# A change to a kernel

A Trainium2 kernel in raw Bass. Each change is traced through the code before it is run; then its result is given, and at the end why.

## The inputs

From the reference program:

~~~python
kernel_name = 'mk_seq_postln_d1_jaxref_r8_41ce86'
_drawn_inputs = setup_inputs
def setup_inputs(seed: int=0):
    np.random.seed(seed)
    _w = jnp.asarray
    def _L0_attn_setup():
        import jax, jax.numpy as jnp
        import numpy as np
        HEADS = 16
        DIM_HEAD = 64
        B, T, C = (4, 256, 128)
        def apply_rope(x):
            d = x.shape[-1]
            seq_len = x.shape[1]
            inv_freq = 1.0 / 10000.0 ** (jnp.arange(0, d, 2, dtype=jnp.float32) / d)
            pos = jnp.arange(seq_len, dtype=jnp.float32)
            ang = pos[:, None] * inv_freq[None, :]
            sin = jnp.sin(ang)[None]
            cos = jnp.cos(ang)[None]
            x1, x2 = (x[..., 0::2], x[..., 1::2])
            rot = jnp.stack([x1 * cos - x2 * sin, x1 * sin + x2 * cos], axis=-1)
            return rot.reshape(x.shape)
        key = jax.random.key(seed)
        ks = jax.random.split(key, 6)
        inner = HEADS * DIM_HEAD
        w = 0.02
        return {'x': jax.random.normal(ks[0], (B, T, C), dtype=jnp.float32), 'Wq': jax.random.normal(ks[1], (C, inner), dtype=jnp.float32) * w, 'Wk': jax.random.normal(ks[2], (C, inner), dtype=jnp.float32) * w, 'Wv': jax.random.normal(ks[3], (C, inner), dtype=jnp.float32) * w, 'Wo': jax.random.normal(ks[4], (inner, C), dtype=jnp.float32) * w, 'bo': jnp.zeros((C,), dtype=jnp.float32)}
    _L0_attn_in = _L0_attn_setup()
    def _L0_ffn_setup():
        import jax, jax.numpy as jnp
        import numpy as np
        B, S, H, E, K, I = (4, 256, 128, 8, 2, 512)
        GATE_EPS = 1e-06
        LN_EPS = 1e-05
        key = jax.random.key(seed)
        k0, k1, k2, k3 = jax.random.split(key, 4)
        x = jax.random.normal(k0, (B, S, H), jnp.float32)
        gate_w = jax.random.normal(k1, (E, H), jnp.float32) * np.float32(np.sqrt(2.0 / (H + E)))
        expert_bias = jnp.zeros((E,), jnp.float32)
        w_up = jax.random.normal(k2, (E, I, H), jnp.float32) * np.float32(np.sqrt(2.0 / (H + I)))
        w_down = jax.random.normal(k3, (E, H, I), jnp.float32) * np.float32(np.sqrt(2.0 / (H + I)))
        return {'x': x, 'gate_w': gate_w, 'expert_bias': expert_bias, 'w_up': w_up, 'w_down': w_down}
    _L0_ffn_in = _L0_ffn_setup()
    _d = {'L0_attn_x': _L0_attn_in['x'], 'L0_attn_Wq': _L0_attn_in['Wq'], 'L0_attn_Wk': _L0_attn_in['Wk'], 'L0_attn_Wv': _L0_attn_in['Wv'], 'L0_attn_Wo': _L0_attn_in['Wo'], 'L0_attn_bo': _L0_attn_in['bo'], 'L0_ffn_gate_w': _L0_ffn_in['gate_w'], 'L0_ffn_expert_bias': _L0_ffn_in['expert_bias'], 'L0_ffn_w_up': _L0_ffn_in['w_up'], 'L0_ffn_w_down': _L0_ffn_in['w_down']}
    _x0 = _d['L0_attn_x']
    _d['L0_attn_x'] = jax.random.normal(jax.random.fold_in(jax.random.key(seed), 1), (8, 512, 128), dtype=_x0.dtype)
    del _x0
    return _d
def setup_inputs(seed=0):
    import zlib
    import numpy as np
    out = dict(_drawn_inputs(seed))
    spreads = {'L0_attn_bo': (0.0, 0.1), 'L0_ffn_expert_bias': (0.0, 0.1)}
    factors = {'L0_attn_Wq': 8.0, 'L0_attn_Wk': 8.0}
    for name, (base, spread) in spreads.items():
        noise = np.random.default_rng([zlib.crc32(name.encode()), seed]).standard_normal(out[name].shape)
        drawn = base * np.exp(spread * noise) if base else spread * noise
        out[name] = jnp.asarray(drawn.astype(out[name].dtype))
    for name, factor in factors.items():
        out[name] = (out[name] * factor).astype(out[name].dtype)
    return out
~~~

## The kernel

This version passes the check below. Parts that the changes do not touch are left out, as marked.

~~~python
import concourse.bass as bass
from concourse import mybir
from contextlib import ExitStack
F32 = mybir.dt.float32
ALU = mybir.AluOpType
ACT = mybir.ActivationFunctionType
AX = mybir.AxisListType
P = 128
B, T, C = 8, 512, 128
D = 64
HEADS = 16
PAIRS = HEADS // 2
E, I = 8, 512
QB = T // P
NT = B * QB
IB = I // P
UNITS = B * PAIRS
BLK = 2 * QB
LAG = 3
K = 2
TILES = (B * T * K + E * (P - 1)) // P + 1
TILES += -TILES % 4
REGION = B * T + P
SPARE = E * REGION
Y0 = TILES * P
ROW = C + 2
XT = 4
LN_EPS = 1e-5
ROUTE = 26
POOL_SET = 16
MAGIC = 1.5 * 2.0 ** 23
I32 = mybir.dt.int32
GATE_EPS = 1e-6
NEG = -3.0e38
HUGE = 3.0e38
def build_block(nc, xT_h, x_h, wqkv_h, wo_h, bo_h, cos_h, sin_h, gate_h, ebias_h, wup_h, wdown_h, xrows, yrows, out_h):
    ctx = ExitStack()
    with ctx:
        def sb(name, shape, dtype=F32):
            return ctx.enter_context(nc.sbuf_tensor(name, shape, dtype))
        def ps(name):
            return ctx.enter_context(nc.psum_tensor(name, [P, 512], F32))
        def sem(name):
            return ctx.enter_context(nc.semaphore(name))
        ident = sb("ident", [P, P])
        causal = sb("causal", [P, T])
        cos_t = sb("cos_t", [P, T])
# ... lines 48 to 63 left out
        xs = [sb(f"xs{i}", [P, T]) for i in range(2)]
        wqkv = [sb(f"wqkv{i}", [P, 3 * P]) for i in range(2)]
        wo = [sb(f"wo{i}", [P, C]) for i in range(2)]
        qT = [sb(f"qT{i}", [P, T]) for i in range(2)]
        kM = [sb(f"kM{i}", [P, 2, T]) for i in range(2)]
        V = [sb(f"V{i}", [P, QB, P]) for i in range(2)]
        PT = [sb(f"PT{i}", [P, 2, QB, T]) for i in range(2)]
        OT = [sb(f"OT{i}", [P, T]) for i in range(2)]
        Sm = [sb(f"Sm{i}", [P, T]) for i in range(2)]
        Pr = [sb(f"Pr{i}", [P, T]) for i in range(4)]
        q_cos, q_rot, k_cos, k_rot = (sb(n, [P, T]) for n in ("q_cos", "q_rot", "k_cos", "k_rot"))
        nmax = sb("nmax", [P, BLK])
        rsum = sb("rsum", [P, BLK])
        rinv = sb("rinv", [P, BLK])
        st = sb("st", [P, QB, 6])
        mv = sb("mv", [P, QB, 2])
# ... lines 80 to 105 left out
        y_row = [sb(f"y_row{i}", [P, 1], I32) for i in range(XT)]
        y_weight = [sb(f"y_weight{i}", [P, 1]) for i in range(XT)]
        st2 = sb("st2", [P, NT, 6])
        mv2 = sb("mv2", [P, 2, NT, 2])
        sd2 = sb("sd2", [P, 2, NT])
        rstd2 = sb("rstd2", [P, 2, NT])
        SB = [ps("SB0"), ps("SB1")]
        TB = [ps("TB0"), ps("TB1")]
        QP, KP = ps("QP"), ps("KP")
        OB, YB = ps("OB"), ps("YB")
        XB, HB, GB, FB = [QP, KP], SB, TB, [OB, YB]
        consts_in = sem("consts_in")
        x_in = sem("x_in")
        xw_in = [sem("xw_in0"), sem("xw_in1")]
        wo_in = [sem("wo_in0"), sem("wo_in1")]
        pool_set = sem("pool_set")
        q_proj, k_proj, v_proj = sem("q_proj"), sem("k_proj"), sem("v_proj")
        q_read, k_read = sem("q_read"), sem("k_read")
        q_mul, k_mul = sem("q_mul"), sem("k_mul")
        q_ready, k_ready, v_ready = sem("q_ready"), sem("k_ready"), sem("v_ready")
        scored = sem("scored")
        maxed = sem("maxed")
# ... lines 128 to 133 left out
        o_ready = sem("o_ready")
        y_done = sem("y_done")
        y_added = sem("y_added")
# ... lines 137 to 167 left out
        def x_tile(b, i):
            return x_acc[:, bass.ds(b * QB + i, 1), :].rearrange("p a c -> p (a c)")
        def y_buf(b):
            flat = PT[b // 4][:, :, :, :].rearrange("p h b q -> p (h b q)")
            n = QB * K * C
            return flat[:, (b % 4) * n:(b % 4 + 1) * n].rearrange("p (t c) -> p t c", t=QB)
        block = ctx.enter_context(nc.Block())
        def wait(eng, semaphore, count):
            if not isinstance(count, int) or count > 0:
                eng.wait_ge(semaphore, count)
        def attention_units(eng, emit, peeled=4):
            for n in range(2):
                emit(n, n, n, 0, n == 0, False)
            with eng.Fori(1, PAIRS // 2) as t:
                for n in range(2):
                    emit(2 * t + n, n, None, 0, False, False)
            with eng.Fori(1, B - 1) as b:
                for n in range(peeled):
                    emit(PAIRS * b + n, n % 2, n, b, False, False)
                if peeled < PAIRS:
                    with eng.Fori(peeled // 2, PAIRS // 2) as t:
                        for n in range(2):
                            emit(PAIRS * b + 2 * t + n, n, None, b, False, False)
            for n in range(PAIRS):
                emit(PAIRS * (B - 1) + n, n % 2, n, B - 1, False, n == PAIRS - 1)
        def tiles(eng, emit):
            for n in range(XT):
                emit(n, n, n == 0, False)
            with eng.Fori(1, TILES // XT - 1) as t:
                for n in range(XT):
                    emit(XT * t + n, n, False, False)
            for n in range(XT):
                emit(TILES - XT + n, n, False, n == XT - 1)
        @block.sync
        def _(sp):
            def load_xw(u, p):
                wait(sp, v_proj, u - 1)
                batch, pair = u // PAIRS, u % PAIRS
                sp.dma_start(xs[p][:, :], xT_h[:, bass.ds(batch * T, T)]).then_inc(xw_in[p], 16)
                sp.dma_start(wqkv[p][:, :], wqkv_h[bass.ds(pair, 1), :, :].rearrange("a c n -> c (a n)")).then_inc(xw_in[p], 16)
            def attention_loads(u, p, n, batch, first, last):
                if first:
                    load_xw(0, 0)
                    for dst, src in ((cos_t, cos_h), (sin_t, sin_h), (bo_t, bo_h), (gate_t, gate_h), (ebias_t, ebias_h)):
                        sp.dma_start(dst[:, :], src).then_inc(consts_in, 16)
                    sp.dma_start(x_acc[:, :, :], x_h.rearrange("(t p) c -> p t c", p=P)).then_inc(x_in, 16)
                    sp.dma_start(wup[:, :], wup_h).then_inc(w_in, 16)
                    sp.dma_start(wdown[:, :, :], wdown_h).then_inc(w_in, 16)
                    sp.wait_ge(pad_set, 1)
                    sp.dma_start(xrows[SPARE:SPARE + P, :], pad_row[:, :]).then_inc(spare_sent, 16)
                if not last:
                    load_xw(u + 1, 1 - p)
                wait(sp, y_done, u - 1)
                sp.dma_start(wo[p][:, :], wo_h[bass.ds((u % PAIRS) * P, P), :]).then_inc(wo_in[p], 16)
            attention_units(sp, attention_loads)
            sp.wait_ge(rows_sent, 16 * B * QB * K)
            sp.wait_ge(pads_sent, 16 * E)
            sp.wait_ge(spare_sent, 16)
            sp.wait_ge(tables_ready, 1)
            def tile_loads(t, s, first, last):
                wait(sp, x_tr, t - XT + 1)
                wait(sp, meta_taken, t - XT + 1)
                row = sp.value_load(tile_row[0:1, bass.ds(t, 1)], min_val=0, max_val=SPARE)
                sp.dma_start(xt[s][:, :], xrows[bass.ds(row, P), :]).then_inc(xt_in[s], 16)
            tiles(sp, tile_loads)
            for s in range(XT):
                sp.wait_ge(ys_sent[s], 16 * (TILES // XT))
            y_v = yrows[Y0:Y0 + B * T * K, :].rearrange("(t p k) c -> p t (k c)", p=P, k=K)
            for b in range(B):
                sp.dma_start(y_buf(b), y_v[:, QB * b:QB * b + QB, :]).then_inc(y_in[b], 16)
            out_v = out_h.rearrange("(t p) c -> p t c", p=P)
            for b in range(B):
                sp.wait_ge(out_ready, b + 1)
                sp.dma_start(out_v[:, QB * b:QB * b + QB, :], f_acc[:, QB * b:QB * b + QB, :]).then_inc(out_sent, 16)
            sp.wait_ge(out_sent, 16 * B)
        @block.gpsimd
        def _(pool):
            for p in range(2):
                nc.gpsimd.memset(kM[p][:, :, :], 0.0).then_inc(pool_set, 1)
            nc.gpsimd.memset(ident[:, :], 0.0).then_inc(pool_set, 1)
            nc.gpsimd.memset(causal[:, :], 0.0).then_inc(pool_set, 1)
            nc.gpsimd.iota(order[:, :], pattern=[[-1, E]], base=E, channel_multiplier=0,
                           allow_small_or_imprecise_dtypes=True).then_inc(pool_set, 1)
            nc.gpsimd.memset(pad_row[:, :], 0.0).then_inc(pad_set, 1)
            nc.gpsimd.memset(before_t[:, :], 1.0).then_inc(pool_set, 1)
            nc.gpsimd.memset(ones_t[:, :], 1.0).then_inc(pool_set, 1)
            for dst, pattern, base, step in (
# ... lines 255 to 257 left out
                nc.gpsimd.iota(dst, pattern=pattern, base=base, channel_multiplier=step,
                               allow_small_or_imprecise_dtypes=True).then_inc(pool_set, 1)
            pool.wait_ge(pool_set, 13)
            nc.gpsimd.affine_select(out=before_t[:, :], in_=before_t[:, :], compare_op=ALU.is_gt, fill=0.0,
# ... lines 262 to 267 left out
            def rotate(u, p):
                pool.wait_ge(q_read, u + 1)
                nc.gpsimd.tensor_tensor(q_rot[:, :], q_rot[:, :], sin_t[:, :], ALU.mult).then_inc(q_mul, 1)
                wait(pool, scored, BLK * (u - 1))
                pool.wait_ge(q_mul, u + 1)
                nc.gpsimd.tensor_tensor(qT[p][:, :], q_cos[:, :], q_rot[:, :], ALU.add).then_inc(q_ready, 1)
                pool.wait_ge(k_read, u + 1)
                nc.gpsimd.tensor_tensor(k_rot[:, :], k_rot[:, :], sin_t[:, :], ALU.mult).then_inc(k_mul, 1)
                pool.wait_ge(k_mul, u + 1)
                for h in range(2):
                    half = slice(D * h, D * h + D)
                    nc.gpsimd.tensor_tensor(kM[p][half, h, :], k_cos[half, :], k_rot[half, :], ALU.add).then_inc(k_ready, 1)
            def send_rows(b, choices):
                for i, k in choices:
                    nc.gpsimd.indirect_dma_start(
                        out=xrows, out_offset=bass.IndirectOffsetOnAxis(ap=slot[:, i, k:k + 1], axis=0),
                        in_=pay[:, i, k, :], in_offset=None).then_inc(rows_sent, 16)
            def rows_ready(b):
                pool.wait_ge(slots_ready, b + 1)
                pool.wait_ge(pay_ready, b + 1)
            def attention(u, p, n, batch, first, last):
                if n == 4 and not (isinstance(batch, int) and batch == 0):
                    rows_ready(batch - 1)
                if n is not None and (n == 0 or n > 4):
                    if not (isinstance(batch, int) and batch == 0):
                        wait(pool, rows_sent, 16 * (QB * K * (batch - 1) + K * max(n - 4, 0)))
                rotate(u, p)
                if n is not None and n >= 4 and not (isinstance(batch, int) and batch == 0):
                    pool.wait_ge(k_ready, 2 * u + 2)
                    pool.sem_inc(rows_turn, 1)
                    send_rows(batch - 1, [(n - 4, 0), (n - 4, 1)])
# ... lines 299 to 303 left out
            for e in range(E):
                nc.gpsimd.indirect_dma_start(
                    out=xrows, out_offset=bass.IndirectOffsetOnAxis(ap=pad_slot[:, e:e + 1], axis=0),
                    in_=pad_row[:, :], in_offset=None).then_inc(pads_sent, 16)
            def send_y(t, s, first, last):
                pool.wait_ge(y_ready, t + 1)
                pool.sem_inc(y_turn, 1)
                nc.gpsimd.indirect_dma_start(
                    out=yrows, out_offset=bass.IndirectOffsetOnAxis(ap=y_row[s][:, :], axis=0),
                    in_=ys[s][:, :], in_offset=None).then_inc(ys_sent[s], 16)
            tiles(pool, send_y)
        @block.tensor
        def _(pe):
            def project_qk(u, p):
                pe.wait_ge(xw_in[p], 32 * (u // 2 + 1))
                wait(pe, v_ready, u)
                nc.tensor.matmul(QP[:, :], wqkv[p][:, 0:P], xs[p][:, :], start=True, stop=True).then_inc(q_proj, 1)
                wait(pe, k_read, u)
                nc.tensor.matmul(KP[:, :], wqkv[p][:, P:2 * P], xs[p][:, :], start=True, stop=True).then_inc(k_proj, 1)
            def project_v(u, p):
                pe.wait_ge(q_read, u + 1)
                for kb in range(QB):
                    last = nc.tensor.matmul(QP[:, kb * P:kb * P + P], xs[p][:, kb * P:kb * P + P],
                                            wqkv[p][:, 2 * P:3 * P], start=True, stop=True)
                last.then_inc(v_proj, 1)
            def score(u, p, j):
                g, h, qb = BLK * u + j, j // QB, j % QB
                wait(pe, maxed, g - 1)
                nc.tensor.matmul(SB[j % 2][:, 0:(qb + 1) * P], qT[p][:, qb * P:qb * P + P], kM[p][:, h, 0:(qb + 1) * P],
                                 start=True, stop=True).then_inc(scored, 1)
            def transpose(u, p, j):
                g, qb = BLK * u + j, j % QB
                pe.wait_ge(normed, g + 1)
                wait(pe, pt_ready, g - 1)
                for kb in range(qb + 1):
                    last = nc.tensor.transpose(TB[j % 2][:, kb * P:kb * P + P], Pr[j % 4][:, kb * P:kb * P + P], ident[:, :])
                last.then_inc(transposed, 1)
            def attend(u, p):
                pe.wait_ge(pt_ready, BLK * (u + 1))
                pe.wait_ge(v_ready, u + 1)
                wait(pe, o_ready, u)
                for kb in range(QB):
                    for h in range(2):
                        last = nc.tensor.matmul(OB[D * h:D * h + D, kb * P:T], V[p][:, kb, D * h:D * h + D],
                                                PT[p][:, h, kb, kb * P:T], start=(kb == 0), stop=(kb == QB - 1))
                last.then_inc(pv_done, 1)
            def project_out(u, p):
                pe.wait_ge(wo_in[p], 16 * (u // 2 + 1))
                pe.wait_ge(o_ready, u + 1)
                wait(pe, y_added, u)
                for i in range(QB):
                    last = nc.tensor.matmul(YB[:, i * P:i * P + P], OT[p][:, i * P:i * P + P], wo[p][:, :],
                                            start=True, stop=True)
                last.then_inc(y_done, 1)
            def transpose_x1(b, outputs):
                pe.wait_ge(x1_ready, b + 1)
                pe.wait_ge(o_ready, outputs)
                for i in range(QB):
                    last = nc.tensor.transpose(OB[:, i * P:i * P + P], pay[:, i, 0, 0:C], ident[:, :])
                last.then_inc(x1_tr, 1)
            def logits(b):
                pe.wait_ge(x1T_ready, b + 1)
                for i in range(QB):
                    last = nc.tensor.matmul(OB[:, i * E:i * E + E], x1T[:, i * P:i * P + P], gate_t[:, :],
                                            start=True, stop=True)
                last.then_inc(logits_done, 1)
            def rank(b, outputs):
                pe.wait_ge(chosen, b + 1)
                pe.wait_ge(o_ready, outputs)
                flat = cc[:, :, :].rearrange("p n e -> p (n e)")
                nc.tensor.matmul(OB[:, 0:QB * E], before_t[:, :], flat, start=True, stop=True)
                nc.tensor.matmul(OB[:, QB * E:2 * QB * E], ones_t[:, :], flat, start=True, stop=True).then_inc(ranked, 1)
            def attention(u, p, n, batch, first, last):
                route = n is not None and not (isinstance(batch, int) and batch == 0)
                if first:
                    project_qk(0, 0)
                    project_v(0, 0)
                    pe.wait_ge(pool_set, POOL_SET)
                pe.wait_ge(q_ready, u + 1)
                pe.wait_ge(k_ready, 2 * u + 2)
                for j in range(BLK):
                    score(u, p, j)
                    if j >= LAG:
                        transpose(u, p, j - LAG)
                    elif not first:
                        transpose(u - 1, 1 - p, BLK + j - LAG)
                    if j == 2 and not last:
                        project_qk(u + 1, 1 - p)
                    if route and n == 2 and j == 1:
                        logits(batch - 1)
                    if j == 4 and not first:
                        if route and n == 2:
                            pe.wait_ge(gate_sub, batch)
                        if route and n == 3:
                            pe.wait_ge(slots_ready, batch)
                        attend(u - 1, 1 - p)
                    if j == 6 and not last:
                        project_v(u + 1, 1 - p)
                    if route and n == 1 and j == 6:
                        transpose_x1(batch - 1, u)
                    if route and n == 2 and j == 6:
                        rank(batch - 1, u)
                    if j == 7 and not first:
                        project_out(u - 1, 1 - p)
            attention_units(pe, attention)
            u = UNITS - 1
            for j in range(BLK - LAG, BLK):
                transpose(u, 1, j)
            attend(u, 1)
# ... lines 413 to 417 left out
            def transpose_x(t, s):
                p = s % 2
                pe.wait_ge(xt_in[s], 16 * (t // XT + 1))
                nc.tensor.transpose(XB[p][:, 0:P], xt[s][:, 0:C], ident[:, :]).then_inc(x_tr, 1)
            def expert(t):
                return pe.value_load(tile_expert[0:1, bass.ds(t, 1)], min_val=0, max_val=E - 1)
            def up(t, s, e):
                p = s % 2
                pe.wait_ge(xT_ready, t + 1)
                nc.tensor.matmul(HB[p][:, :], xT[p][:, :], wup[:, bass.ds(e * I, I)], start=True, stop=True).then_inc(up_done, 1)
            def transpose_h(t, s):
                p = s % 2
                pe.wait_ge(gelu_done, t + 1)
                for ib in range(IB):
                    last = nc.tensor.transpose(GB[p][:, ib * P:ib * P + P], hid[p][:, ib * P:ib * P + P], ident[:, :])
                last.then_inc(h_tr, 1)
            def down(t, s, e):
                p = s % 2
                pe.wait_ge(hT_ready, t + 1)
                wait(pe, y_ready, t - 1)
                for ib in range(IB):
                    last = nc.tensor.matmul(FB[p][:, 0:C], hT[p][:, ib * P:ib * P + P],
                                            wdown[:, bass.ds(e * IB + ib, 1), :].rearrange("p a c -> p (a c)"),
                                            start=(ib == 0), stop=(ib == IB - 1))
                last.then_inc(down_done, 1)
            def ffn(t, s, first, last):
                if first:
                    pe.wait_ge(tables_ready, 1)
                    pe.wait_ge(w_in, 32)
                    pe.wait_ge(slots_ready, B)
                    pe.wait_ge(y_added, UNITS)
                    pe.wait_ge(v_ready, UNITS)
                    transpose_x(0, 0)
                e_up = expert(t)
# ... lines 452 to 461 left out
            for t in (TILES - 2, TILES - 1):
                down(t, t % XT, expert(t))
        @block.scalar
        def _(act):
            def copy_v(u, p):
                act.wait_ge(v_proj, u + 1)
                nc.scalar.activation(V[p][:, :, :], QP[:, :].rearrange("k (b f) -> k b f", b=QB), ACT.Copy).then_inc(v_ready, 1)
            def exp(u, p, j):
                g, qb = BLK * u + j, j % QB
                act.wait_ge(maxed, g + 1)
                wait(act, transposed, g - 3)
                n = (qb + 1) * P
                nc.scalar.activation(Pr[j % 4][:, 0:n], Sm[j % 2][:, 0:n], ACT.Exp, bias=nmax[:, j:j + 1], scale=-1.0,
                                     accum_out=rsum[:, j:j + 1]).then_inc(exped, 1)
            def copy_pt(u, p, j):
                h, qb = j // QB, j % QB
                act.wait_ge(transposed, BLK * u + j + 1)
                nc.scalar.activation(PT[p][:, h, 0:qb + 1, qb * P:qb * P + P],
                                     TB[j % 2][:, 0:(qb + 1) * P].rearrange("k (b q) -> k b q", q=P),
                                     ACT.Copy).then_inc(pt_ready, 1)
            def copy_o(u, p):
                act.wait_ge(pv_done, u + 1)
                nc.scalar.activation(OT[p][:, :], OB[:, :], ACT.Copy).then_inc(o_ready, 1)
            def root(b):
                act.wait_ge(eps_set, 1)
                act.wait_ge(var_ready, b + 1)
                nc.scalar.activation(sd[:, :], mv[:, :, 1], ACT.Sqrt, bias=eps_t[:, 0:1]).then_inc(sd_ready, 1)
            def copy_x1T(b):
                act.wait_ge(x1_tr, b + 1)
                nc.scalar.activation(x1T[:, :], OB[:, :], ACT.Copy).then_inc(x1T_ready, 1)
            def copy_rows(b):
                act.wait_ge(x1_ready, b + 1)
                nc.scalar.activation(pay[:, :, 1, 0:C], pay[:, :, 0, 0:C], ACT.Copy).then_inc(pay_ready, 1)
                nc.scalar.activation(x_acc[:, bass.ds(b * QB, QB), :], pay[:, :, 0, 0:C], ACT.Copy).then_inc(x1_kept, 1)
            def exp_logits(b):
                act.wait_ge(gate_sub, b + 1)
                nc.scalar.activation(wt[:, :, :], lg[:, :, :], ACT.Exp).then_inc(gate_exp, 1)
            def attention(u, p, n, batch, first, last):
                route = n is not None and not (isinstance(batch, int) and batch == 0)
                if first:
                    copy_v(0, 0)
                for j in range(BLK):
                    exp(u, p, j)
                    if j >= LAG:
                        copy_pt(u, p, j - LAG)
                    elif not first:
                        copy_pt(u - 1, 1 - p, BLK + j - LAG)
                    if j == 5 and not first:
                        copy_o(u - 1, 1 - p)
                    if j == 7 and not last:
                        copy_v(u + 1, 1 - p)
                    if route and (n, j) == (1, 1):
                        root(batch - 1)
                    if route and (n, j) == (1, 7):
                        copy_x1T(batch - 1)
                    if route and (n, j) == (2, 3):
                        exp_logits(batch - 1)
                    if route and (n, j) == (2, 5):
                        copy_rows(batch - 1)
            attention_units(act, attention)
            u = UNITS - 1
            for j in range(BLK - LAG, BLK):
                copy_pt(u, 1, j)
            copy_o(u, 1)
# ... lines 526 to 529 left out
            def copy_xT(t, s):
                act.wait_ge(x_tr, t + 1)
                nc.scalar.activation(xT[s % 2][:, :], XB[s % 2][:, 0:P], ACT.Copy).then_inc(xT_ready, 1)
            def ffn(t, s, first, last):
                if first:
                    copy_xT(0, 0)
                if not last:
                    copy_xT(t + 1, s + 1)
                act.wait_ge(up_done, t + 1)
                wait(act, h_tr, t - 1)
                nc.scalar.activation(hid[s % 2][:, :], HB[s % 2][:, :], ACT.Gelu).then_inc(gelu_done, 1)
            tiles(act, ffn)
            n_root = 0
            for k in range(B + 1):
                for n, b in ((0, k), (1, k - 1)):
                    if 0 <= b < B:
                        n_root += 1
                        act.wait_ge(var2, n_root)
                        nc.scalar.activation(sd2[:, n, QB * b:QB * b + QB], mv2[:, n, QB * b:QB * b + QB, 1],
                                             ACT.Sqrt).then_inc(root2, 1)
        @block.vector
        def _(dve):
            steps = [0]
            def done(ins):
                steps[0] += 1
                ins.then_inc(chain, 1)
                dve.wait_ge(chain, steps[0])
            swap = [i ^ 1 for i in range(32)]
            def rope_q(u):
                dve.wait_ge(q_proj, u + 1)
                wait(dve, q_ready, u)
                nc.vector.tensor_tensor(q_cos[:, :], QP[:, :], cos_t[:, :], ALU.mult)
                nc.vector.stream_shuffle(q_rot[:, :], QP[:, :], swap).then_inc(q_read, 1)
            def rope_k(u):
                dve.wait_ge(k_proj, u + 1)
                wait(dve, k_ready, 2 * u)
                nc.vector.tensor_tensor(k_cos[:, :], KP[:, :], cos_t[:, :], ALU.mult)
                nc.vector.stream_shuffle(k_rot[:, :], KP[:, :], swap).then_inc(k_read, 1)
            def mask_max(u, j):
                n = (j % QB + 1) * P
                nc.vector.tensor_tensor_reduce(out=Sm[j % 2][:, 0:n], in0=SB[j % 2][:, 0:n], in1=causal[:, T - n:T],
                                               scale=-0.125, scalar=HUGE, op0=ALU.add, op1=ALU.min,
                                               accum_out=nmax[:, j:j + 1]).then_inc(maxed, 1)
            def invert(u, j):
                dve.wait_ge(exped, BLK * u + j + 1)
                nc.vector.reciprocal(rinv[:, j:j + 1], rsum[:, j:j + 1]).then_inc(inverted, 1)
            def norm(u, j):
                n = (j % QB + 1) * P
                dve.wait_ge(inverted, BLK * u + j + 1)
                nc.vector.tensor_scalar(Pr[j % 4][:, 0:n], Pr[j % 4][:, 0:n], rinv[:, j:j + 1], None,
                                        ALU.mult).then_inc(normed, 1)
            def add_y(u):
                b = u // PAIRS
                tiles = x_acc[:, bass.ds(b * QB, QB), :]
                dve.wait_ge(y_done, u + 1)
                wait(dve, y_added, u)
                nc.vector.tensor_tensor(tiles, YB[:, :].rearrange("t (b c) -> t b c", b=QB), tiles,
                                        ALU.add).then_inc(y_added, 1)
            def over_e(t):
                return t[:, :].unsqueeze(2).to_broadcast([P, QB, E])
            def over_t(t):
                return t[:, :].unsqueeze(1).to_broadcast([P, QB, E])
            def linked(b, i, ins):
                ins.then_inc(route_step, 1)
                dve.wait_ge(route_step, ROUTE * b + i)
            def read_stats(b):
                for i in range(QB):
                    last = nc.vector.bn_stats(st[:, i, :], x_tile(b, i))
                last.then_inc(stats_done, 1)
            def sum_stats(b):
                for i in range(QB):
                    last = nc.vector.bn_aggr(mv[:, i, :], st[:, i, :])
                last.then_inc(var_ready, 1)
            def norm_x1(b):
                dve.wait_ge(sd_ready, b + 1)
                linked(b, 1, nc.vector.reciprocal(rstd[:, :], sd[:, :]))
                wait(dve, rows_sent, 16 * QB * K * b)
                for i in range(QB):
                    last = nc.vector.tensor_scalar(pay[:, i, 0, 0:C], x_tile(b, i), mv[:, i, 0:1], rstd[:, i:i + 1],
                                                   ALU.subtract, ALU.mult)
                last.then_inc(x1_ready, 1)
            def shift_logits(b):
                dve.wait_ge(logits_done, b + 1)
                linked(b, 2, nc.vector.tensor_tensor(lg[:, :, :], OB[:, 0:QB * E].rearrange("p (n e) -> p n e", e=E),
                                                     over_t(ebias_t), ALU.add))
                linked(b, 3, nc.vector.tensor_reduce(m1[:, :], lg[:, :, :], AX.X, ALU.max))
                nc.vector.tensor_tensor(lg[:, :, :], lg[:, :, :], over_e(m1), ALU.subtract).then_inc(gate_sub, 1)
            def pick(b, i, weights, best, chosen):
                linked(b, i, nc.vector.tensor_reduce(best[:, :], weights[:, :, :], AX.X, ALU.max))
                linked(b, i + 1, nc.vector.tensor_tensor(chosen[:, :, :], weights[:, :, :], over_e(best), ALU.is_equal))
                linked(b, i + 2, nc.vector.tensor_tensor(chosen[:, :, :], chosen[:, :, :], over_t(order), ALU.mult))
                linked(b, i + 3, nc.vector.tensor_reduce(s1[:, :], chosen[:, :, :], AX.X, ALU.max))
                linked(b, i + 4, nc.vector.tensor_tensor(chosen[:, :, :], chosen[:, :, :], over_e(s1), ALU.is_equal))
            def first_choice(b):
                dve.wait_ge(gate_exp, b + 1)
                linked(b, 4, nc.vector.tensor_reduce(s1[:, :], wt[:, :, :], AX.X, ALU.add))
                linked(b, 5, nc.vector.reciprocal(s1[:, :], s1[:, :]))
                linked(b, 6, nc.vector.tensor_tensor(wt[:, :, :], wt[:, :, :], over_e(s1), ALU.mult))
                pick(b, 7, wt, m1, c1)
            def second_choice(b):
                linked(b, 12, nc.vector.scalar_tensor_tensor(out=w2[:, :, :], in0=c1[:, :, :], scalar=-2.0,
                                                             in1=wt[:, :, :], op0=ALU.mult, op1=ALU.add))
                pick(b, 13, w2, m2, c2)
                nc.vector.tensor_tensor(cc[:, :, :], c1[:, :, :], c2[:, :, :], ALU.add).then_inc(chosen, 1)
                linked(b, 18, nc.vector.scalar_tensor_tensor(out=den[:, :], in0=m1[:, :], scalar=GATE_EPS, in1=m2[:, :],
                                                             op0=ALU.add, op1=ALU.add))
                linked(b, 19, nc.vector.reciprocal(den[:, :], den[:, :]))
                for k, best in ((0, m1), (1, m2)):
                    nc.vector.tensor_tensor(pay[:, :, k, C], best[:, :], den[:, :], ALU.mult)
            def find_slots(b):
                dve.wait_ge(ranked, b + 1)
                linked(b, 20, nc.vector.tensor_copy(before_n[:, 0, :], next_row[:, :]))
# ... lines 642 to 653 left out
            def attention(u, p, n, batch, first, last):
                route = n is not None and not (isinstance(batch, int) and batch == 0)
                if first:
                    dve.wait_ge(consts_in, 16 * 5)
                    rope_q(0)
                    rope_k(0)
                    dve.wait_ge(x_in, 16)
                    done(nc.vector.tensor_tensor(x_acc[:, :, :], x_acc[:, :, :],
                                                 bo_t[:, :].unsqueeze(1).to_broadcast([P, NT, C]), ALU.add))
                    nc.vector.memset(eps_t[:, :], LN_EPS).then_inc(eps_set, 1)
                    dve.wait_ge(pool_set, POOL_SET)
                for j in range(BLK):
                    at = (n, j) if route else None
                    if at == (1, 1):
                        dve.wait_ge(y_added, u - 1)
                    if at == (1, 2):
                        dve.wait_ge(stats_done, batch)
                    dve.wait_ge(scored, BLK * u + j + 1)
                    before = (u, j - 2) if j >= 2 else None if first else (u - 1, BLK + j - 2)
                    if before:
                        invert(*before)
                    mask_max(u, j)
                    if before:
                        norm(*before)
                    if j == 3 and not last:
                        rope_q(u + 1)
                    if j == 4 and not last:
                        rope_k(u + 1)
                    if j == 0 and not (isinstance(u, int) and u < 2):
                        add_y(u - 2)
                    for place, step in (((1, 1), read_stats), ((1, 2), sum_stats), ((1, 4), norm_x1), ((2, 2), shift_logits),
                                        ((2, 4), first_choice), ((2, 5), second_choice), ((3, 1), find_slots)):
                        if at == place:
                            step(batch - 1)
            attention_units(dve, attention)
            for j in (BLK - 2, BLK - 1):
                invert(UNITS - 1, j)
                norm(UNITS - 1, j)
            add_y(UNITS - 2)
            add_y(UNITS - 1)
            dve.wait_ge(y_added, UNITS)
            read_stats(B - 1)
            dve.wait_ge(stats_done, B)
# ... lines 697 to 707 left out
            def by_expert(t):
                return t[0:1, 0:E].unsqueeze(1).to_broadcast([1, TILES, E])
            def by_tile(t):
                return t[0:1, :].unsqueeze(2).to_broadcast([1, TILES, E])
# ... lines 712 to 725 left out
            def take_meta(t, s):
                wait(dve, ys_sent[s], 16 * (t // XT))
                dve.wait_ge(xt_in[s], 16 * (t // XT + 1))
                nc.vector.tensor_tensor(y_row[s][:, :], xt[s][:, C + 1:C + 2], pad_id[:, bass.ds(t, 1)], ALU.max)
                nc.vector.tensor_copy(y_weight[s][:, :], xt[s][:, C:C + 1]).then_inc(meta_taken, 1)
            def ffn(t, s, first, last):
                if not (isinstance(t, int) and t < 1):
                    copy_hT(t - 1, (s - 1) % XT)
                    take_meta(t - 1, (s - 1) % XT)
                if not (isinstance(t, int) and t < 2):
                    weight_y(t - 2, (s - 2) % XT)
            def copy_hT(t, s):
                dve.wait_ge(h_tr, t + 1)
                nc.vector.tensor_copy(hT[s % 2][:, :], GB[s % 2][:, :]).then_inc(hT_ready, 1)
            def weight_y(t, s):
                dve.wait_ge(meta_taken, t + 1)
                dve.wait_ge(down_done, t + 1)
                nc.vector.tensor_scalar(ys[s][:, :], FB[s % 2][:, 0:C], y_weight[s][:, :], None, ALU.mult).then_inc(y_ready, 1)
            tiles(dve, ffn)
            copy_hT(TILES - 1, XT - 1)
# ... lines 746 to 748 left out
            def stats2(n, b):
                for i in range(QB * b, QB * b + QB):
                    last = nc.vector.bn_stats(st2[:, i, :], f_acc[:, i, :])
                done(last)
                for i in range(QB * b, QB * b + QB):
                    last = nc.vector.bn_aggr(mv2[:, n, i, :], st2[:, i, :])
                done(last)
                nc.vector.tensor_scalar(mv2[:, n, QB * b:QB * b + QB, 1], mv2[:, n, QB * b:QB * b + QB, 1], LN_EPS, None,
                                        ALU.add).then_inc(var2, 1)
            def norm2(n, b, roots):
                dve.wait_ge(root2, roots)
                done(nc.vector.reciprocal(rstd2[:, n, QB * b:QB * b + QB], sd2[:, n, QB * b:QB * b + QB]))
                for i in range(QB * b, QB * b + QB):
                    last = nc.vector.tensor_scalar(f_acc[:, i, :], f_acc[:, i, :], mv2[:, n, i, 0:1], rstd2[:, n, i:i + 1],
                                                   ALU.subtract, ALU.mult)
                return last
# ... lines 765 to 781 left out
def rope_tables():
    import numpy as np
    inv_freq = (np.float32(1.0) / np.float32(10000.0) ** (np.arange(0, D, 2, dtype=np.float32) / np.float32(D))).astype(np.float32)
    ang = (np.arange(T, dtype=np.float32)[None, :] * inv_freq[:, None]).astype(np.float32)
    sign = np.array([-1.0, 1.0], np.float32)[:, None]
    cos = np.tile(np.repeat(np.cos(ang), 2, axis=0), (2, 1))
    sin = np.tile((np.sin(ang)[:, None, :] * sign).reshape(D, T), (2, 1))
    return np.ascontiguousarray(cos, np.float32), np.ascontiguousarray(sin, np.float32)
def kernel(**inputs):
# ... lines 791 to 812 left out
    args = [nc.dram_tensor(k, v.shape, mybir.dt.from_np(v.dtype), kind="ExternalInput").ap() for k, v in arrays.items()]
    args.append(nc.dram_tensor("xrows", (SPARE + P, ROW), F32, kind="Internal").ap())
    args.append(nc.dram_tensor("yrows", (Y0 + B * T * K, C), F32, kind="Internal").ap())
    out = nc.dram_tensor("out_0", (B * T, C), F32, kind="ExternalOutput").ap()
# ... lines 817 to 820 left out
~~~

## The check

Each version is built for the chip and then run in the instruction-level simulator with its race detector on. The run must end, and the outputs must be finite and agree with the reference within bounds. A version can fail by a data race, a semaphore race, a deadlock, NaN or inf, wrong values, a read of memory that it has not written, or a refusal by the build. The simulator fills memory that was never written with NaN and refuses most reads of bytes that still belong to an earlier tile.

## Change 1, to the kernel above

~~~diff
--- before.py
+++ after.py
@@ -16,7 +16,7 @@
 IB = I // P
 UNITS = B * PAIRS
 BLK = 2 * QB
-LAG = 3
+LAG = 4
 K = 2
 TILES = (B * T * K + E * (P - 1)) // P + 1
 TILES += -TILES % 4
@@ -25,6 +25,7 @@
 Y0 = TILES * P
 ROW = C + 2
 XT = 4
+QJ, KJ, VJ, AJ, YJ = 0, 2, 4, 5, 7
 LN_EPS = 1e-5
 ROUTE = 26
 POOL_SET = 16
@@ -69,8 +70,8 @@
         V = [sb(f"V{i}", [P, QB, P]) for i in range(2)]
         PT = [sb(f"PT{i}", [P, 2, QB, T]) for i in range(2)]
         OT = [sb(f"OT{i}", [P, T]) for i in range(2)]
-        Sm = [sb(f"Sm{i}", [P, T]) for i in range(2)]
-        Pr = [sb(f"Pr{i}", [P, T]) for i in range(4)]
+        Sm = [sb(f"Sm{i}", [P, T]) for i in range(4)]
+        Pr = [sb(f"Pr{i}", [P, T]) for i in range(BLK)]
         q_cos, q_rot, k_cos, k_rot = (sb(n, [P, T]) for n in ("q_cos", "q_rot", "k_cos", "k_rot"))
         nmax = sb("nmax", [P, BLK])
         rsum = sb("rsum", [P, BLK])
@@ -109,11 +110,11 @@
         mv2 = sb("mv2", [P, 2, NT, 2])
         sd2 = sb("sd2", [P, 2, NT])
         rstd2 = sb("rstd2", [P, 2, NT])
-        SB = [ps("SB0"), ps("SB1")]
+        SB = [ps(f"SB{i}") for i in range(4)]
         TB = [ps("TB0"), ps("TB1")]
-        QP, KP = ps("QP"), ps("KP")
-        OB, YB = ps("OB"), ps("YB")
-        XB, HB, GB, FB = [QP, KP], SB, TB, [OB, YB]
+        AB = ps("AB")
+        OB = ps("OB")
+        XB, HB, GB, FB = [AB, SB[3]], SB[0:2], TB, [OB, SB[2]]
         consts_in = sem("consts_in")
         x_in = sem("x_in")
         xw_in = [sem("xw_in0"), sem("xw_in1")]
@@ -314,34 +315,35 @@
             tiles(pool, send_y)
         @block.tensor
         def _(pe):
-            def project_qk(u, p):
+            def project_q(u, p):
                 pe.wait_ge(xw_in[p], 32 * (u // 2 + 1))
                 wait(pe, v_ready, u)
-                nc.tensor.matmul(QP[:, :], wqkv[p][:, 0:P], xs[p][:, :], start=True, stop=True).then_inc(q_proj, 1)
-                wait(pe, k_read, u)
-                nc.tensor.matmul(KP[:, :], wqkv[p][:, P:2 * P], xs[p][:, :], start=True, stop=True).then_inc(k_proj, 1)
+                nc.tensor.matmul(AB[:, :], wqkv[p][:, 0:P], xs[p][:, :], start=True, stop=True).then_inc(q_proj, 1)
+            def project_k(u, p):
+                pe.wait_ge(q_read, u + 1)
+                nc.tensor.matmul(AB[:, :], wqkv[p][:, P:2 * P], xs[p][:, :], start=True, stop=True).then_inc(k_proj, 1)
             def project_v(u, p):
-                pe.wait_ge(q_read, u + 1)
+                pe.wait_ge(k_read, u + 1)
                 for kb in range(QB):
-                    last = nc.tensor.matmul(QP[:, kb * P:kb * P + P], xs[p][:, kb * P:kb * P + P],
+                    last = nc.tensor.matmul(AB[:, kb * P:kb * P + P], xs[p][:, kb * P:kb * P + P],
                                             wqkv[p][:, 2 * P:3 * P], start=True, stop=True)
                 last.then_inc(v_proj, 1)
             def score(u, p, j):
                 g, h, qb = BLK * u + j, j // QB, j % QB
-                wait(pe, maxed, g - 1)
-                nc.tensor.matmul(SB[j % 2][:, 0:(qb + 1) * P], qT[p][:, qb * P:qb * P + P], kM[p][:, h, 0:(qb + 1) * P],
+                wait(pe, maxed, g - 3)
+                nc.tensor.matmul(SB[j % 4][:, 0:(qb + 1) * P], qT[p][:, qb * P:qb * P + P], kM[p][:, h, 0:(qb + 1) * P],
                                  start=True, stop=True).then_inc(scored, 1)
             def transpose(u, p, j):
                 g, qb = BLK * u + j, j % QB
                 pe.wait_ge(normed, g + 1)
                 wait(pe, pt_ready, g - 1)
                 for kb in range(qb + 1):
-                    last = nc.tensor.transpose(TB[j % 2][:, kb * P:kb * P + P], Pr[j % 4][:, kb * P:kb * P + P], ident[:, :])
+                    last = nc.tensor.transpose(TB[j % 2][:, kb * P:kb * P + P], Pr[j][:, kb * P:kb * P + P], ident[:, :])
                 last.then_inc(transposed, 1)
             def attend(u, p):
                 pe.wait_ge(pt_ready, BLK * (u + 1))
                 pe.wait_ge(v_ready, u + 1)
-                wait(pe, o_ready, u)
+                wait(pe, y_added, u)
                 for kb in range(QB):
                     for h in range(2):
                         last = nc.tensor.matmul(OB[D * h:D * h + D, kb * P:T], V[p][:, kb, D * h:D * h + D],
@@ -350,14 +352,13 @@
             def project_out(u, p):
                 pe.wait_ge(wo_in[p], 16 * (u // 2 + 1))
                 pe.wait_ge(o_ready, u + 1)
-                wait(pe, y_added, u)
                 for i in range(QB):
-                    last = nc.tensor.matmul(YB[:, i * P:i * P + P], OT[p][:, i * P:i * P + P], wo[p][:, :],
+                    last = nc.tensor.matmul(OB[:, i * P:i * P + P], OT[p][:, i * P:i * P + P], wo[p][:, :],
                                             start=True, stop=True)
                 last.then_inc(y_done, 1)
             def transpose_x1(b, outputs):
                 pe.wait_ge(x1_ready, b + 1)
-                pe.wait_ge(o_ready, outputs)
+                pe.wait_ge(y_added, outputs)
                 for i in range(QB):
                     last = nc.tensor.transpose(OB[:, i * P:i * P + P], pay[:, i, 0, 0:C], ident[:, :])
                 last.then_inc(x1_tr, 1)
@@ -369,14 +370,15 @@
                 last.then_inc(logits_done, 1)
             def rank(b, outputs):
                 pe.wait_ge(chosen, b + 1)
-                pe.wait_ge(o_ready, outputs)
+                pe.wait_ge(y_added, outputs)
                 flat = cc[:, :, :].rearrange("p n e -> p (n e)")
                 nc.tensor.matmul(OB[:, 0:QB * E], before_t[:, :], flat, start=True, stop=True)
                 nc.tensor.matmul(OB[:, QB * E:2 * QB * E], ones_t[:, :], flat, start=True, stop=True).then_inc(ranked, 1)
             def attention(u, p, n, batch, first, last):
                 route = n is not None and not (isinstance(batch, int) and batch == 0)
                 if first:
-                    project_qk(0, 0)
+                    project_q(0, 0)
+                    project_k(0, 0)
                     project_v(0, 0)
                     pe.wait_ge(pool_set, POOL_SET)
                 pe.wait_ge(q_ready, u + 1)
@@ -387,23 +389,25 @@
                         transpose(u, p, j - LAG)
                     elif not first:
                         transpose(u - 1, 1 - p, BLK + j - LAG)
-                    if j == 2 and not last:
-                        project_qk(u + 1, 1 - p)
-                    if route and n == 2 and j == 1:
+                    if j == QJ and not last:
+                        project_q(u + 1, 1 - p)
+                    if j == KJ and not last:
+                        project_k(u + 1, 1 - p)
+                    if route and (n, j) == (2, 1):
+                        transpose_x1(batch - 1, u - 1)
+                    if route and (n, j) == (2, 4):
                         logits(batch - 1)
-                    if j == 4 and not first:
+                    if route and (n, j) == (3, 2):
+                        rank(batch - 1, u - 1)
+                    if j == VJ and not last:
+                        project_v(u + 1, 1 - p)
+                    if j == AJ and not first:
                         if route and n == 2:
                             pe.wait_ge(gate_sub, batch)
                         if route and n == 3:
                             pe.wait_ge(slots_ready, batch)
                         attend(u - 1, 1 - p)
-                    if j == 6 and not last:
-                        project_v(u + 1, 1 - p)
-                    if route and n == 1 and j == 6:
-                        transpose_x1(batch - 1, u)
-                    if route and n == 2 and j == 6:
-                        rank(batch - 1, u)
-                    if j == 7 and not first:
+                    if j == YJ and not first:
                         project_out(u - 1, 1 - p)
             attention_units(pe, attention)
             u = UNITS - 1
@@ -465,13 +469,13 @@
         def _(act):
             def copy_v(u, p):
                 act.wait_ge(v_proj, u + 1)
-                nc.scalar.activation(V[p][:, :, :], QP[:, :].rearrange("k (b f) -> k b f", b=QB), ACT.Copy).then_inc(v_ready, 1)
+                nc.scalar.activation(V[p][:, :, :], AB[:, :].rearrange("k (b f) -> k b f", b=QB), ACT.Copy).then_inc(v_ready, 1)
             def exp(u, p, j):
                 g, qb = BLK * u + j, j % QB
                 act.wait_ge(maxed, g + 1)
-                wait(act, transposed, g - 3)
+                wait(act, transposed, g - BLK + 1)
                 n = (qb + 1) * P
-                nc.scalar.activation(Pr[j % 4][:, 0:n], Sm[j % 2][:, 0:n], ACT.Exp, bias=nmax[:, j:j + 1], scale=-1.0,
+                nc.scalar.activation(Pr[j][:, 0:n], Sm[j % 4][:, 0:n], ACT.Exp, bias=nmax[:, j:j + 1], scale=-1.0,
                                      accum_out=rsum[:, j:j + 1]).then_inc(exped, 1)
             def copy_pt(u, p, j):
                 h, qb = j // QB, j % QB
@@ -506,17 +510,17 @@
                         copy_pt(u, p, j - LAG)
                     elif not first:
                         copy_pt(u - 1, 1 - p, BLK + j - LAG)
-                    if j == 5 and not first:
+                    if j == VJ + 1 and not last:
+                        copy_v(u + 1, 1 - p)
+                    if j == AJ + 1 and not first:
                         copy_o(u - 1, 1 - p)
-                    if j == 7 and not last:
-                        copy_v(u + 1, 1 - p)
-                    if route and (n, j) == (1, 1):
+                    if route and (n, j) == (1, 3):
                         root(batch - 1)
-                    if route and (n, j) == (1, 7):
+                    if route and (n, j) == (2, 2):
                         copy_x1T(batch - 1)
-                    if route and (n, j) == (2, 3):
+                    if route and (n, j) == (2, 6):
                         exp_logits(batch - 1)
-                    if route and (n, j) == (2, 5):
+                    if route and (n, j) == (3, 0):
                         copy_rows(batch - 1)
             attention_units(act, attention)
             u = UNITS - 1
@@ -558,16 +562,16 @@
             def rope_q(u):
                 dve.wait_ge(q_proj, u + 1)
                 wait(dve, q_ready, u)
-                nc.vector.tensor_tensor(q_cos[:, :], QP[:, :], cos_t[:, :], ALU.mult)
-                nc.vector.stream_shuffle(q_rot[:, :], QP[:, :], swap).then_inc(q_read, 1)
+                nc.vector.tensor_tensor(q_cos[:, :], AB[:, :], cos_t[:, :], ALU.mult)
+                nc.vector.stream_shuffle(q_rot[:, :], AB[:, :], swap).then_inc(q_read, 1)
             def rope_k(u):
                 dve.wait_ge(k_proj, u + 1)
                 wait(dve, k_ready, 2 * u)
-                nc.vector.tensor_tensor(k_cos[:, :], KP[:, :], cos_t[:, :], ALU.mult)
-                nc.vector.stream_shuffle(k_rot[:, :], KP[:, :], swap).then_inc(k_read, 1)
+                nc.vector.tensor_tensor(k_cos[:, :], AB[:, :], cos_t[:, :], ALU.mult)
+                nc.vector.stream_shuffle(k_rot[:, :], AB[:, :], swap).then_inc(k_read, 1)
             def mask_max(u, j):
                 n = (j % QB + 1) * P
-                nc.vector.tensor_tensor_reduce(out=Sm[j % 2][:, 0:n], in0=SB[j % 2][:, 0:n], in1=causal[:, T - n:T],
+                nc.vector.tensor_tensor_reduce(out=Sm[j % 4][:, 0:n], in0=SB[j % 4][:, 0:n], in1=causal[:, T - n:T],
                                                scale=-0.125, scalar=HUGE, op0=ALU.add, op1=ALU.min,
                                                accum_out=nmax[:, j:j + 1]).then_inc(maxed, 1)
             def invert(u, j):
@@ -576,14 +580,14 @@
             def norm(u, j):
                 n = (j % QB + 1) * P
                 dve.wait_ge(inverted, BLK * u + j + 1)
-                nc.vector.tensor_scalar(Pr[j % 4][:, 0:n], Pr[j % 4][:, 0:n], rinv[:, j:j + 1], None,
+                nc.vector.tensor_scalar(Pr[j][:, 0:n], Pr[j][:, 0:n], rinv[:, j:j + 1], None,
                                         ALU.mult).then_inc(normed, 1)
             def add_y(u):
                 b = u // PAIRS
                 tiles = x_acc[:, bass.ds(b * QB, QB), :]
                 dve.wait_ge(y_done, u + 1)
                 wait(dve, y_added, u)
-                nc.vector.tensor_tensor(tiles, YB[:, :].rearrange("t (b c) -> t b c", b=QB), tiles,
+                nc.vector.tensor_tensor(tiles, OB[:, :].rearrange("t (b c) -> t b c", b=QB), tiles,
                                         ALU.add).then_inc(y_added, 1)
             def over_e(t):
                 return t[:, :].unsqueeze(2).to_broadcast([P, QB, E])
@@ -675,14 +679,14 @@
                     mask_max(u, j)
                     if before:
                         norm(*before)
-                    if j == 3 and not last:
+                    if j == QJ + 1 and not last:
                         rope_q(u + 1)
-                    if j == 4 and not last:
+                    if j == KJ + 1 and not last:
                         rope_k(u + 1)
                     if j == 0 and not (isinstance(u, int) and u < 2):
                         add_y(u - 2)
-                    for place, step in (((1, 1), read_stats), ((1, 2), sum_stats), ((1, 4), norm_x1), ((2, 2), shift_logits),
-                                        ((2, 4), first_choice), ((2, 5), second_choice), ((3, 1), find_slots)):
+                    for place, step in (((1, 1), read_stats), ((1, 2), sum_stats), ((1, 5), norm_x1), ((2, 5), shift_logits),
+                                        ((2, 7), first_choice), ((3, 0), second_choice), ((3, 3), find_slots)):
                         if at == place:
                             step(batch - 1)
             attention_units(dve, attention)
~~~

### Trace

1. The hunks, in order.
   - `LAG` goes 3→4, and `QJ, KJ, VJ, AJ, YJ = 0, 2, 4, 5, 7` is new.
   - SBUF: `Sm` goes 2→4 buffers and `Pr` 4→8.
   - PSUM: `SB` goes 2→4. `QP`/`KP` merge into `AB`, and `OB`/`YB` merge into `OB`. `XB`, `HB` and `FB` are remapped.
   - PE: `project_qk` is split, and `project_v` waits on `k_read`. `score` waits `g - 3`, `transpose` reads `Pr[j]`, and `attend` waits on `y_added`. `project_out` writes `OB` and loses its `y_added` wait; the route steps wait on `y_added`. The step positions move.
   - ACT: `copy_v` reads `AB` and moves to j=5, `copy_o` moves to j=6, `exp` waits `g - BLK + 1`, and route places move.
   - DVE: rope reads `AB` at j=1 and j=3, `Sm`/`SB` are indexed `j % 4`, `add_y` reads `OB`, and route places move.

2. Space. PSUM holds 4 `SB` + 2 `TB` + `AB` + `OB` = 8 tensors of 2 KiB, and the Trainium skill's PSUM page gives 8 banks. SBUF grows by 2×2 KiB for `Sm` and 4×2 KiB for `Pr`, 12 KiB in all. The full total needs declarations that are left out, so it cannot be formed.

3. Does `AB` stay safe with three tenants? For u=0, Q is written, then `project_k` waits `q_read` ≥ 1, `project_v` waits `k_read` ≥ 1, and `copy_v(0)` waits `v_proj` ≥ 1. `project_q(1)` waits `v_ready` ≥ 1. For a middle unit u=10, `project_q(11)` at j=0 waits `v_ready` ≥ 11, met by `copy_v(10)` in unit 9 at j=5. `project_k(11)` at j=2 needs `rope_q(11)` at DVE j=1, and `project_v(11)` at j=4 needs `rope_k(11)` at j=3. Each wait points to an earlier step, so there is no cycle, and each tenant is read before the next writes.

4. Scores. `score` at g waits `maxed` ≥ g-3, so row g-4 of the same `SB[j % 4]` is consumed. For g=4 that is `maxed` ≥ 1. `Sm[j % 4]`: before `mask_max(u, j)` the DVE runs `invert(u, j-2)`, which waits `exped`, so `exp` of row g-4 has read its buffer. Both are ordered.

5. `Pr[j]`: `exp` waits `transposed` ≥ g-7, so row g-8 has left the buffer. For g=8 that is `transposed` ≥ 1, given by `transpose(0,0)` at PE j=4 of unit 0. For rows 4 to 7 of a unit the transposes come in the next unit at j=0 to 3, earlier than the later `exp`. `rsum[:, j]` and `rinv[:, j]` of the previous unit are spent by then, since `normed` precedes `transposed`. `TB[j % 2]` is held by `pt_ready` ≥ g-1, which means row g-2 was copied at ACT step j-2. It holds.

6. `OB`. `attend(u-1)` waits `y_added` ≥ u-1, which `add_y(u-2)` reaches at DVE j=0 of unit u. `copy_o(u-1)` at ACT j=6 sets `o_ready` = u, and `project_out(u-1)` at j=7 waits for that before overwriting `OB`. The removed `y_added` wait in `project_out` is carried by `attend`. `OT[p]` is rewritten only after `pv_done`, which follows `project_out` of the earlier unit. No fault there.

7. Route on `OB`. `transpose_x1` at (2,1) waits `y_added` ≥ u-1. `copy_x1T` follows at (2,2), `logits` at (2,4) waits `x1T_ready`, `shift_logits` runs at DVE (2,5), and `attend` at PE (2,5) first waits `gate_sub`. `rank` at (3,2) needs `chosen` from DVE (3,0), which needs `exp_logits` at ACT (2,6). `attend` at (3,5) waits `slots_ready` from (3,3). `find_slots` is partly left out and is not judged. Dependencies go forward.

8. `V`. The question: who protects `V[1 - p]` when `copy_v(u + 1, 1 - p)` overwrites it? There are two buffers, so units u-1 and u+1 share one. Its reader is `attend(u - 1, 1 - p)`, using `V[p][:, kb, D * h:D * h + D]` with that parity. The new PE order in unit u is `project_v(u + 1, 1 - p)` at `j == VJ` = 4, then `attend(u - 1, 1 - p)` at `j == AJ` = 5. `copy_v` has one wait, `act.wait_ge(v_proj, u + 1)` in its own numbering.

9. Run u=1, p=1. PE j=4: `score(1,4)`, `transpose(1,0)`, then `project_v(2, 0)`, raising `v_proj` to 3. PE j=5: `score(1,5)`, `transpose(1,1)`, then `attend(0, 0)` reads `V[0]` in eight matmuls, after `pt_ready` ≥ 8, `v_ready` ≥ 1 and no `y_added` wait (count 0). ACT j=5: `exp(1,5)`, `copy_pt(1,1)`, then `copy_v(2, 0)` waits `v_proj` ≥ 3 and writes all of `V[0]`. At this point `V[0]` must still hold unit 0.

10. Does any earlier ACT wait stand behind `attend(0)`? `copy_pt(1,1)` waits `transposed` ≥ 10, raised by `transpose(1,1)`, which PE issues before `attend(0, 0)`. `exp(1,5)` waits `maxed` ≥ 14, fed by `score(1,5)`, also before it. The first ACT wait on `pv_done` is `copy_o(0, 0)` at j=6, after `copy_v`. In the old order `attend` stood at j=4 and `project_v` at j=6, so `v_proj` followed the reads; the Trainium skill's TensorE page states that matmuls complete in program order, and that now works the wrong way round. Nor does `attend` wait for `copy_v(2)`: `v_ready` ≥ 1 is already met. The write and the reads are unordered.

11. Does it recur? u=0 skips `attend`, and `copy_v(1, 1)` fills an unused `V[1]`. u=1 through 62 all have the pair. At u=63 `last` drops the projection. Every middle unit repeats the conflict.

12. Remaining places. `PT[p]` rewritten by `copy_pt(u, 0)` at j=4 follows `transposed` of unit u, after `attend(u-2)` in PE order. In the FFN, `XB` uses `AB` and `SB[3]`, `FB` uses `OB` and `SB[2]`, and the first `transpose_x` waits `y_added` ≥ UNITS and `v_ready` ≥ UNITS. The PE tail and part of `ffn` are left out.

13. Weighing. No cycle was found in the printed waits, and banks fit. The one fault is `copy_v(u + 1)` writing `V[1 - p]` against `attend(u - 1)` reading it, first at u=1, with no semaphore path either way on any schedule. Wrong attention values could follow, but the race detector should meet the unordered accesses first. The forecast is a data race on `V[0]`.

Verdict before the run: it fails with a data race (chance of passing: 3 in 100).

### Result

The version failed with a data race.

~~~text
RaceCondition: Single-core race (core 0)
WRITE(V0) without proper synchronization with prior op READ(V0) which is PE instruction #56, but this WRITE is only synchronized with PE instructions through #55.
Prior Instruction I-1170 :  PE Matmult wait:S[v_ready]>=1 out=[dt.float32@OB_set:[[512, 64], [1, 512]]] in=[dt.float32@PT0_set:[[4096, 128], [1, 512]], dt.float32@V0_set:[[512, 128], [1, 64]]] start_tensor_calc=True stop_tensor_calc=False tile_size=(128, 64) tile_position=(0, 0) 
Current Instruction I-3944 : ACT Activation wait:S[v_proj]>=3 out=[dt.float32@V0_set:[[512, 128], [1, 512]]] in=[dt.float32@AB_set:[[512, 128], [1, 512]], 0, 1, 0] func=ActivationFunctionType.Copy  update:S[v_ready]++1
~~~

## Trying a fix

Steps 8 to 10 found this fault. The ACT write I-3944 with `v_proj` >= 3 is `copy_v(2, 0)`; the PE read I-1170 with `v_ready` >= 1 belongs to `attend(0, 0)`. `VJ` = 4 puts `project_v` before `attend`; it must follow it.

~~~diff
--- before.py
+++ after.py
@@ -26,5 +26,5 @@
 ROW = C + 2
 XT = 4
-QJ, KJ, VJ, AJ, YJ = 0, 2, 4, 5, 7
+QJ, KJ, VJ, AJ, YJ = 0, 2, 6, 5, 7
 LN_EPS = 1e-5
 ROUTE = 26
~~~

With `VJ` = 6, `project_v(u + 1)` is issued after `attend(u - 1)`, so `v_proj` >= u + 2 covers every read of the old `V`. `copy_v` moves to ACT j=7, after `copy_o`, and the next `project_q` finds its `v_ready` count without a cycle. `attend` stays at 5, because `gate_sub` comes from DVE (2,5). No memory is added. The remaining risk is a second race in the merged `OB` or `AB`, or in the left-out tail and FFN lines. Chance of passing: 88 in 100.

The patched version passed the check.

The run confirms that `V` is ordered once `project_v` follows `attend`; the patched version was not run on a chip. It cures the fault. It gives up the earlier place of `project_v` and `copy_v`, which return to j=6 and j=7, while the rest of the change stays. Another place to mend, which no run tested, is a wait in `copy_v(u, p)` for `pv_done` of at least u-1.

## Why change 1 failed

The code decides this case. A semaphore raised by a PE matmul covers the PE matmuls issued before it and none issued after it, because matmuls complete in program order. A wait for `v_proj` therefore protects the reads of `V` only where `attend` is issued before `project_v`.

The base kernel had that order on PE, and on ACT `copy_o`, with its `pv_done` wait, stood ahead of `copy_v`. The change took away both protections.

A chip can be harmed too: the Trainium skill's architecture page calls unsynchronised concurrent access to the same memory a real hazard.

The trace in hindsight. Steps 8, 9 and 10 decided it and hold: they found the pair and then looked for any earlier ACT wait that could cover the reads.

Step 5 is loose in one place: "ACT step j-2" holds only if `j` is the PE loop's step. With `j` as the row index that `g` uses, `LAG` = 4 puts the copy of row g-2 at ACT step j+2; the `pt_ready` wait guards `TB` either way.

Steps 7 and 12 left open what the left-out parts of `find_slots`, of `ffn` and of the PE tail do. The patched version passes with the merged `AB` and `OB` banks, the four `SB` tensors and the moved route steps, so the check found no second fault in them under its order of steps.

To carry over. When a change moves the producer of a double-buffered tile earlier in an engine's program, check that the semaphore releasing the overwrite is still raised after the last read of the old contents, or that another wait ahead of the overwrite covers that read.
